# A change to a kernel

A Trainium2 kernel in raw Bass. Each change is traced through the code before it is run; then its result is given, and at the end why.

## The inputs

From the reference program:

~~~python
kernel_name = 'mk_xattn_ffn_d4_seqx_r8_81bec6'
~~~

The reference program's inputs, by name, type and shape:

~~~text
x: float32 [32, 128, 128]
ctx_1024: float32 [32, 128, 128]
fside_Bx16_0: float32 [32, 16]
mask_BxS2_if0: int32 [32, 128]
L0_xattn_w_q: float32 [128, 128]
L0_xattn_b_q: float32 [128]
L0_xattn_w_k: float32 [128, 128]
L0_xattn_b_k: float32 [128]
L0_xattn_w_v: float32 [128, 128]
L0_xattn_b_v: float32 [128]
L0_xattn_w_out: float32 [128, 128]
L0_xattn_b_out: float32 [128]
L0_ffn_w_freq_real: float32 [128, 128]
L0_ffn_w_freq_imag: float32 [128, 128]
L0_ffn_bias: float32 [128]
L1_xattn_Wk: float32 [128, 128]
L1_xattn_bk: float32 [128]
L1_xattn_Wv: float32 [128, 128]
L1_xattn_bv: float32 [128]
L1_xattn_Wq: float32 [128, 128]
L1_xattn_bq: float32 [128]
L1_xattn_Woff: float32 [80, 128]
L1_xattn_boff: float32 [80]
L1_xattn_Wo: float32 [128, 128]
L1_xattn_bo: float32 [128]
L1_ffn_gate_w: float32 [8, 128]
L1_ffn_w_up: float32 [8, 384, 128]
L1_ffn_w_down: float32 [8, 128, 192]
L1_ffn_sg_gate: float32 [192, 128]
L1_ffn_sg_up: float32 [192, 128]
L1_ffn_sg_down: float32 [128, 192]
L2_xattn_ln1_w: float32 [128]
L2_xattn_ln1_b: float32 [128]
L2_xattn_ln2_w: float32 [128]
L2_xattn_ln2_b: float32 [128]
L2_xattn_Wq: float32 [128, 1024]
L2_xattn_Wkv: float32 [128, 2048]
L2_xattn_Wout: float32 [1024, 128]
L2_ffn_router_w: float32 [128, 8]
L2_ffn_router_b: float32 [8]
L2_ffn_w1: float32 [8, 128, 1024]
L2_ffn_w2: float32 [8, 512, 128]
L3_xattn_Wq: float32 [128, 128]
L3_xattn_bq: float32 [128]
L3_xattn_Wk: float32 [128, 128]
L3_xattn_bk: float32 [128]
L3_ffn_gate_w: float32 [64, 128]
L3_ffn_gate_bias: float32 [64]
L3_ffn_Wg: float32 [64, 88, 128]
L3_ffn_Wu: float32 [64, 88, 128]
L3_ffn_Wd: float32 [64, 128, 88]
L3_ffn_Sg: float32 [176, 128]
L3_ffn_Su: float32 [176, 128]
L3_ffn_Sd: float32 [128, 176]
~~~

## The kernel

This version passes the check below. Parts that the changes do not touch are left out, as marked.

~~~python
from contextlib import ExitStack
import numpy as np
import concourse.bass as bass
from concourse import mybir
F32 = mybir.dt.float32
BF16 = mybir.dt.bfloat16
I32 = mybir.dt.int32
U16 = mybir.dt.uint16
U32 = mybir.dt.uint32
ALU = mybir.AluOpType
ACT = mybir.ActivationFunctionType
X = mybir.AxisListType.X
ds = bass.ds
P = 128
B = 32
GB = 4
G = B // GB
GT = GB * P
# ... lines 19 to 21 left out
H = 16
# ... lines 23 to 26 left out
    def __init__(self, sem, per, earlier=0):
        self.sem, self.per, self.credit = sem, per, per + 1 + earlier
    def at(self, g, n):
        return g * self.per + (self.credit + n)
# ... lines 31 to 39 left out
def run_sequences(eng, step, chain=None, links=0):
    c = lambda g: (Chain(eng, chain, g, links),) if chain else ()
    with eng.Fori(0, G - 1) as g:
        cs = c(g)
        for b in range(1, GB + 1):
            step(g, b, *cs)
    cs = c(G - 1)
    for b in range(1, GB):
        step(G - 1, b, *cs)
def more(g, b):
    return not isinstance(g, int) or g * GB + b < B
# ... lines 51 to 62 left out
    def take(self, n, dt=F32):
        words = n if dt == F32 else (n + 1) // 2
        assert self.used + words <= self.words, (self.used, words, self.words)
        at = self.words - self.used - words if self.from_end else self.used
        v = self.tensor[:, at:at + words]
        self.used += words
        return v if dt == F32 else v.bitcast(dt)
# ... lines 70 to 74 left out
        self.bank = [self.psum[:, i * 512:(i + 1) * 512] for i in range(8)]
# ... lines 76 to 89 left out
    def shared_counter(self, name, per, loops, credit=CREDIT):
        if name not in self.shared_sems:
            self.shared_sems[name] = [self.sem(name), 0]
            if credit:
                self.credits.append(Counter(self.shared_sems[name][0], credit - 1))
        entry = self.shared_sems[name]
        c = Counter(entry[0], per)
        c.credit = credit + entry[1]
        entry[1] += per * loops
        return c
def take_stats(core, b):
    return core.nc.vector.bn_stats(core.ln_stat[:, ds(b * 6, 6)], core.x[:, ds(b * P, P)]).then_inc(core.ln_sems[0], 1)
def layernorm(core, src, start, dst_t, t_scale=None, t_bias=None, taken=False, twice=False, buffers=None):
# ... lines 103 to 113 left out
    st = stat.rearrange("p (b s) -> p b s", s=6)
# ... lines 115 to 124 left out
    def dve_moments(v):
        v.wait_ge(stats_done, (n + 1) * B)
        nc.vector.tensor_tensor(mean, st[:, :, 1], st[:, :, 4], ALU.add).then_inc(chain, 1)
        nc.vector.tensor_tensor(delta, st[:, :, 1], st[:, :, 4], ALU.subtract).then_inc(chain, 1)
        nc.vector.tensor_tensor(dev, st[:, :, 2], st[:, :, 5], ALU.add).then_inc(chain, 1)
# ... lines 130 to 164 left out
    def act(a):
        with a.Fori(0, G) as g:
            for half in range(2):
                a.wait_ge(turned.sem, turned.at(g, half + 1))
                out = dst_t[:, ds(g * GT + half * 2 * P, 2 * P)]
                if t_scale is None:
                    ins = nc.scalar.activation(out, core.bank[half][:, 0:2 * P], ACT.Copy)
                else:
                    ins = nc.scalar.activation(out, core.bank[half][:, 0:2 * P], ACT.Identity,
                                               bias=t_bias, scale=t_scale)
                ins.then_inc(copied.sem, 1)
    return dict(dve=dve, dve_stats=dve_stats, dve_moments=dve_moments, dve_normalise=dve_normalise,
                pool=pool, pe=pe, act=act), (copied.sem, copied.at(G, 0))
def stage_attention0(core, arena, start):
    nc, d, bank = core.nc, core.dram, core.bank
    DH, QUADS = P // H, H // GB
    SCALE = 1.0 / DH ** 0.5
    xnT, ctxT, x = core.xnT, core.ctxT, core.x
# ... lines 183 to 189 stand in the diff
    vm = arena.take(GB * H * 40)
    ones = arena.take(P)
    nm = arena.take(2 * H)
    nm2 = [arena.take(P, BF16) for _ in range(2)]
    nmT = [arena.take(P, BF16) for _ in range(2)]
    pT = [arena.take(GT) for _ in range(2 * QUADS)]
    rsum = arena.take(P)
    aoT = arena.take(P)
    w_in = core.sem("a0_w_in")
# ... lines 199 to 205 stand in the diff
    mx = core.shared_counter("att_mx", GB * QUADS, G)
    nms = core.shared_counter("att_nms", GB, G)
    nmt = core.shared_counter("att_nmt", GB, G)
    nmc = core.shared_counter("att_nmc", GB, G)
    st = core.shared_counter("att_st", GB * QUADS, G)
    ex = core.shared_counter("att_ex", GB * QUADS, G)
    av = core.shared_counter("att_av", GB, G)
    aon = core.shared_counter("att_aon", GB, G)
# ... lines 214 to 216 left out
    def load(s):
        s.dma_start(w, d["a0_w"]).then_inc(w_in, 16)
        s.dma_start(bqk, d["a0_bqk"]).then_inc(w_in, 16)
        s.dma_start(core.bias_all, d["bias_rows"]).then_inc(w_in, 16)
        s.dma_start(core.bf16_all.bitcast(U16), d["consts_bf16"]).then_inc(w_in, 16)
        s.dma_start(ctxT[:, :], d["ctxT"]).then_inc(w_in, 16)
    def pool(p):
        nc.gpsimd.memset(vm, 0.0).then_inc(ones_set, 1)
        nc.gpsimd.memset(ones, 0.0).then_inc(ones_set, 1)
        p.wait_ge(ones_set, 2)
        for r in range(4):
# ... lines 228 to 246 stand in the diff
    def dve(v):
# ... lines 248 to 253 stand in the diff
            for t in range(QUADS):
                nc.vector.tensor_reduce(n[:, t * 4:t * 4 + 4], bank[t][:, :].rearrange("p (h k) -> p h k", h=4),
                                        X, ALU.max, negate=True).then_inc(mx.sem, 1)
        def split_max(g, b, c):
            n = nm[:, b % 2 * H:b % 2 * H + H]
            v.wait_ge(nmt.sem, nmt.at(g, b - 1))
            v.wait_ge(mx.sem, mx.at(g, (b + 1) * QUADS))
            parts = nm2[b % 2].rearrange("p (j s h) -> p j s h", s=2, h=H)
            every = n.unsqueeze(1).to_broadcast([P, 4, H])
            c.link(nc.vector.tensor_copy(parts[:, :, 0, :], every))
            nc.vector.tensor_tensor(parts[:, :, 1, :], every, parts[:, :, 0, :], ALU.subtract).then_inc(nms.sem, 1)
# ... lines 265 to 267 left out
            v.wait_ge(yd.sem, yd.at(g, b))
            nc.vector.tensor_tensor(aoT, bank[6][:, 0:P], rsum, ALU.mult).then_inc(aon.sem, 1)
        def update(g, b):
            v.wait_ge(yd.sem, yd.at(g, b + 1))
            xs = x[:, ds((g * GB + b) * P, P)]
            nc.vector.tensor_tensor(xs, xs, bank[6][:, 2 * P:3 * P], ALU.add).then_inc(xd.sem, 1)
        def stats(g, b):
            v.wait_ge(xd.sem, xd.at(g, b + 1))
            take_stats(core, g * GB + b)
# ... lines 277 to 289 stand in the diff
        step(0, 0, c)
        run_sequences(v, step, chain, c.n)
        normalise(G - 1, GB - 1, Chain(v, chain, G - 1, chain.per - 1))
        update(G - 1, GB - 1)
        stats(G - 1, GB - 1)
    def pe(t):
        fns["pe"](t)
        t.wait_ge(w_in, 80)
        t.wait_ge(ln_sem, ln_n)
        def rows(j):
# ... lines 300 to 306 stand in the diff
                    ins = nc.tensor.matmul(bank[j][:, r * P:(r + 1) * P], qm[b % GB][rows(j), r * P:(r + 1) * P],
                                           kT[rows(j), b % GB * P:(b % GB + 1) * P], start=True, stop=True)
                    if r == 3:
                        ins.then_inc(nat.sem, 1)
        def turn_max(g, b):
# ... lines 312 to 318 stand in the diff
            quads = (2 * pair, 2 * pair + 1)
            for q in quads:
                nc.tensor.matmul(bank[4 + q % 2], kT[rows(q), b % GB * P:(b % GB + 1) * P], qm[b % GB][rows(q), :],
                                 start=True, stop=False)
            for r in range(4):
                for q in quads:
                    h = q * 4 + r
                    ins = nc.tensor.matmul(bank[4 + q % 2][:, r * P:(r + 1) * P],
                                           core.sel_head[rows(q), h * P:(h + 1) * P], nmT[b % 2][rows(q), :],
                                           start=False, stop=r == 3)
                    if r == 3:
                        ins.then_inc(st.sem, 1)
        def weigh(g, b):
            t.wait_ge(ex.sem, ex.at(g, (b + 1) * QUADS))
            t.wait_ge(ones_set, 6)
            t.wait_ge(aon.sem, aon.at(g, b))
            t.wait_ge(xd.sem, xd.at(g, b))
            for part in range(2):
                for r in range(4):
                    for q in range(QUADS):
                        weights = ones[:, r * 32:(r + 1) * 32] if part else \
                            vm[:, (b % GB * QUADS + q) * 160 + r * 32:(b % GB * QUADS + q) * 160 + (r + 1) * 32]
                        ins = nc.tensor.matmul(bank[6][rows(q), part * P:(part + 1) * P], weights,
                                               pT[b % 2 * QUADS + q][:, r * P:(r + 1) * P], start=r == 0, stop=r == 3)
            ins.then_inc(av.sem, 1)
        def project_out(g, b):
            t.wait_ge(aon.sem, aon.at(g, b + 1))
            nc.tensor.matmul(bank[6][:, 2 * P:3 * P], aoT, wo, start=True, stop=False)
            nc.tensor.matmul(bank[6][:, 2 * P:3 * P], core.ones_row, core.bias["a0_out"], start=False, stop=True) \
# ... lines 348 to 354 stand in the diff
            t.wait_ge(ct.sem, ct.at(g, b + 1))
            nc.tensor.matmul(bank[7][:, 3 * P:4 * P], cT[:, b % GB * P:(b % GB + 1) * P], wv, start=True, stop=False)
            nc.tensor.matmul(bank[7][:, 3 * P:4 * P], core.ones_row, core.bias["a0_v"], start=False, stop=True) \
# ... lines 358 to 383 stand in the diff
        a.wait_ge(ones_set, 6)
        def copy_max(g, b):
            a.wait_ge(nmt.sem, nmt.at(g, b + 1))
            a.wait_ge(st.sem, st.at(g, (b - 1) * QUADS))
            nc.scalar.activation(nmT[b % 2], bank[7][:, 0:P // 2].bitcast(BF16), ACT.Copy).then_inc(nmc.sem, 1)
        def exps(g, b, pair):
            a.wait_ge(st.sem, st.at(g, b * QUADS + 2 * pair + 2))
            for q in (2 * pair, 2 * pair + 1):
                a.wait_ge(av.sem, av.at(g, b - 1))
                nc.scalar.activation(pT[b % 2 * QUADS + q], bank[4 + q % 2], ACT.Exp, scale=SCALE).then_inc(ex.sem, 1)
        def copy_qkv(g, b):
# ... lines 395 to 403 stand in the diff
            nc.scalar.activation(out, bank[7][:, 3 * P:4 * P].rearrange("p (h e) -> p h e", h=H), ACT.Copy).then_inc(qkv.sem, 1)
        def step(g, b):
            exps(g, b, 0)
            copy_qkv(g, b + 2)
            exps(g, b, 1)
            if more(g, b + 1):
                copy_max(g, b + 1)
        copy_qkv(0, 0)
# ... lines 412 to 414 left out
        run_sequences(a, step)
    return dict(load=load, pool=pool, dve=dve, pe=pe, act=act), [(xd.sem, xd.at(G, 0))]
def stage_fourier_ffn(core, arena, start):
    nc, d, bank = core.nc, core.dram, core.bank
# ... lines 419 to 423 left out
    xT = arena.take(GT)
    fns, ln_done = layernorm(core, x, start, dst_t=xnT, taken=True)
    w_in = core.sem("f0_w_in")
# ... lines 427 to 432 left out
    def pool(p):
        fns["pool"](p)
        p.wait_ge(*ln_done)
        with p.Fori(0, G) as g:
            for half in range(2):
                p.wait_ge(yd.sem, yd.at(g, half - 1))
                nc.gpsimd.tensor_copy(xT[:, half * 2 * P:(half + 1) * 2 * P],
                                      xnT[:, ds(g * GT + half * 2 * P, 2 * P)]).then_inc(ct.sem, 1)
    def pe(t):
# ... lines 442 to 451 left out
        with t.Fori(0, G) as g:
            for half in range(2):
                t.wait_ge(ct.sem, ct.at(g, half + 1))
                t.wait_ge(xd.sem, xd.at(g, half - 1))
                for b in range(2):
                    out = bank[2 + half][:, b * P:(b + 1) * P]
                    nc.tensor.matmul(out, xT[:, (half * 2 + b) * P:(half * 2 + b + 1) * P], m, start=True, stop=False)
                    ins = nc.tensor.matmul(out, core.ones_row, core.bias["ffn0"], start=False, stop=True)
# ... lines 460 to 466 left out
    def dve(v):
        fns["dve"](v)
        with v.Fori(0, G) as g:
            for half in range(2):
                v.wait_ge(yd.sem, yd.at(g, half + 1))
                xs = x[:, ds(g * GT + half * 2 * P, 2 * P)]
# ... lines 473 to 477 left out
def run_lagged(step, eng, chain=None, links=0):
    c = lambda g: (Chain(eng, chain, g, links),) if chain else ()
    with eng.Fori(0, G - 2) as g:
        cs = c(g)
        for b in range(2, GB + 2):
            step(g, b, *cs)
        assert not chain or cs[0].n == links + chain.per, (cs[0].n, links, chain.per)
    cs = c(G - 2)
    for b in range(2, 2 * GB + 2):
        step(G - 2, b, *cs)
def stage_attention1(core, arena, start):
    nc, d, bank = core.nc, core.dram, core.bank
    x, xnT, ctxT = core.x, core.xnT, core.ctxT
    NK, DH = 5, P // H
# ... lines 492 to 504 left out
    qpT, qn = arena.take(GT), arena.take(GT)
    cT = arena.take(GT)
# ... lines 507 to 510 left out
    kvs = [arena.take(3 * GT, BF16) for _ in range(2)]
# ... lines 512 to 521 left out
    w_in, set_, pre = core.sem("a1_w_in"), core.sem("a1_set"), core.sem("a1_pre")
# ... lines 523 to 569 left out
    def pool(p):
        for sem, n in start:
# ... lines 572 to 583 left out
        def split_kv(g, b):
            p.wait_ge(kvd.sem, kvd.at(g, b + 1))
            k4 = parts(b)
            nc.gpsimd.tensor_tensor(k4[:, 1, 0], kvr, ones[:, 0:1].to_broadcast([P, 2 * P]), ALU.mult).then_inc(kvl.sem, 1)
            p.wait_ge(kvl.sem, kvl.at(g, 2 * b + 1))
            nc.gpsimd.tensor_tensor(k4[:, 2, 0], kvr, k4[:, 1, 0], ALU.subtract).then_inc(kvl.sem, 1)
        def step(g, b):
            if more(g, b + 2):
                turn_in(g, b + 2)
            if more(g, b + 1):
                split_kv(g, b + 1)
# ... lines 595 to 599 left out
        run_lagged(step, p)
# ... lines 601 to 607 left out
    def pe(t):
# ... lines 609 to 615 left out
        def project_q(g, b):
            nc.tensor.matmul(bank[6], wq, xnT[:, ds((g * GB + b) * P, GT)], start=True, stop=True).then_inc(qpj.sem, 1)
        def offsets(g, b):
            t.wait_ge(qpc.sem, qpc.at(g, b // GB + 1))
            for i in range(GB):
                out = bank[6][:, i * R:(i + 1) * R]
                nc.tensor.matmul(out, qpT[:, i * P:(i + 1) * P], woff, start=True, stop=False)
                ins = nc.tensor.matmul(out, core.ones_row, core.bias["a1_off"], start=False, stop=True)
# ... lines 624 to 629 left out
        def project_kv(g, b):
# ... lines 631 to 633 left out
            nc.tensor.matmul(out, core.ones_row, core.bias["a1_kv"], start=False, stop=True).then_inc(kvp.sem, 1)
# ... lines 635 to 671 left out
        def project_out(g, b):
            t.wait_ge(cxc.sem, cxc.at(g, b + 1))
            nc.tensor.matmul(bank[7][:, P:2 * P], cxT, wo, start=True, stop=False)
            nc.tensor.matmul(bank[7][:, P:2 * P], core.ones_row, core.bias["a1_out"], start=False, stop=True) \
                .then_inc(yd.sem, 1)
        def step(g, b):
            if not more(g, b):
                t.wait_ge(xd.sem, xd.at(g, b - 2))
                turn_ctx(g, b - 2)
                project_out(g, b - 2)
                return
            for m in range(OCTS):
                n = b * OCTS + m
                if more(g, (n + 2) // OCTS):
                    places(g, n + 2)
                sample(g, n)
                if m == 1 and more(g, b + 1):
                    t.wait_ge(offr.sem, offr.at(g, (b + 2) // GB + 1) if more(g, b + 2) else offr.at(G, 0))
                    t.wait_ge(qnc.sem, qnc.at(g, (b + 1) // 2 + 1))
                    project_kv(g, b + 1)
                if m == 1 and b >= 2:
                    turn_ctx(g, b - 2)
                if m == 3 and b >= 2:
                    project_out(g, b - 2)
                if m == 4 and b % GB == 1 and more(g, b + 3):
                    t.wait_ge(kvd.sem, kvd.at(g, b + 2))
                    project_q(g, b + 3)
                if m == 4 and b % 2 == 0 and more(g, b + 2):
                    t.wait_ge(kvd.sem, kvd.at(g, b + 2))
                    turn_q(g, b + 2)
                if m == 5 and more(g, b + 1):
                    t.wait_ge(xd.sem, xd.at(g, b - 1))
                    turn_rows(g, b + 1)
                if m == 6 and b % GB == 1 and more(g, b + 3):
                    offsets(g, b + 3)
# ... lines 707 to 717 left out
        run_lagged(step, t)
    def act(a):
# ... lines 720 to 722 left out
        def copy_q(g, b):
            a.wait_ge(qpj.sem, qpj.at(g, b // GB + 1))
            nc.scalar.activation(qpT, bank[6], ACT.Identity, bias=bq).then_inc(qpc.sem, 1)
# ... lines 726 to 756 left out
        def step(g, b):
            if not more(g, b):
                if more(g, b - 1):
                    copy_values(g, b - 1, NK - 1)
                    exps(g, b - 1)
                copy_ctx(g, b - 2)
                return
            for m in range(OCTS):
                if m not in DVE_OCTS:
                    onehot(g, b * OCTS + m)
                if m == 1 and b:
                    copy_values(g, b - 1, NK - 1)
                if m == 3 and b >= 2:
                    copy_ctx(g, b - 2)
                if m == 3 and b:
                    exps(g, b - 1)
                if m in (3, 5, 7, 9):
                    copy_values(g, b, (m - 3) // 2)
                if m == 4 and more(g, b + 1):
                    high_part(g, b + 1)
                if m == 6 and b % GB == 1 and more(g, b + 3):
                    copy_q(g, b + 3)
                if m == 6 and b % 2 == 0 and more(g, b + 2):
                    copy_qn(g, b + 2)
                if m == 7 and more(g, b + 1):
                    copy_rows(g, b + 1)
# ... lines 783 to 788 left out
        run_lagged(step, a)
    def dve(v):
# ... lines 791 to 804 left out
        def spread(row, g, b):
            return row[:, ds(g * GB + b, GB)].unsqueeze(2).to_broadcast([P, GB, R])
        def wrap_turns(g, b, c):
            v.wait_ge(off.sem, off.at(g, b // GB + 1))
            nc.vector.tensor_tensor(v3(t_), v3(bank[6][:, 0:GB * R]),
                                    ref.unsqueeze(1).to_broadcast([P, GB, R]), ALU.add).then_inc(offr.sem, 1)
            v.wait_ge(offr.sem, offr.at(g, b // GB + 1))
            c.link(nc.vector.tensor_tensor(t_, t_, token.to_broadcast([P, GB * R]), ALU.add))
# ... lines 813 to 849 left out
        def key_products(g, b, k):
# ... lines 851 to 856 left out
            nc.vector.tensor_tensor(prod[:, k * 2 * P:(k + 1) * 2 * P].rearrange("p (i h e) -> p i h e", i=2, h=H), g4,
                                    q4.unsqueeze(1).to_broadcast([P, 2, H, DH]), ALU.mult).then_inc(kp.sem, 1)
        def scores(g, b, ch):
# ... lines 860 to 867 left out
            nc.vector.tensor_tensor(s3, s3, mxs.unsqueeze(1).to_broadcast([P, NK, H]), ALU.subtract) \
                .then_inc(scd.sem, 1)
        def weights(g, b, ch):
# ... lines 871 to 873 left out
            ch.link(nc.vector.scalar_tensor_tensor(by_head(pw), by_head(ee), 0.5,
                                                   sm.unsqueeze(1).to_broadcast([P, NK, H]), ALU.mult, ALU.mult))
            at = b % GB * 2 * R
            nc.vector.tensor_tensor(aw.rearrange("p (k i h) -> p k i h", i=2, h=H),
                                    w01[:, at:at + 2 * R].rearrange("p (k i h) -> p k i h", i=2, h=H),
                                    by_head(pw).unsqueeze(2).to_broadcast([P, NK, 2, H]), ALU.mult) \
                .then_inc(awd.sem, 1)
        def weigh_values(g, b):
            v.wait_ge(awd.sem, awd.at(g, b + 1))
            v.wait_ge(gc.sem, gc.at(g, (b + 1) * NK))
            nc.vector.tensor_tensor(pv.rearrange("p (r e) -> p r e", e=DH),
                                    gv[b % 2].rearrange("p (r e) -> p r e", e=DH),
                                    aw.unsqueeze(2).to_broadcast([P, 2 * R, DH]), ALU.mult).then_inc(vpd.sem, 1)
# ... lines 887 to 895 left out
        def step(g, b, c):
            if b and more(g, b - 1):
                key_products(g, b - 1, NK - 1)
                scores(g, b - 1, c)
            if not more(g, b):
                if more(g, b - 1):
                    weights(g, b - 1, c)
                    weigh_values(g, b - 1)
                update(g, b - 2)
                if more(g, b - 1):
                    sum_values(g, b - 1)
                return
            key_products(g, b, 0)
            if more(g, b + 1):
                rest_part(g, b + 1)
            if b:
                weights(g, b - 1, c)
            for m in DVE_OCTS[0:1]:
                onehot(g, b * OCTS + m)
            if b >= 2:
                update(g, b - 2)
            if b % GB == 3 and more(g, b + 1):
                place_rows(g, b + 1, c)
            key_products(g, b, 1)
            if b:
                weigh_values(g, b - 1)
            if b % GB == 2 and more(g, b + 2):
                wrap_rest(g, b + 2, c)
            key_products(g, b, 2)
            if b:
                sum_values(g, b - 1)
            for m in DVE_OCTS[1:2]:
                onehot(g, b * OCTS + m)
            if b % GB == 2 and more(g, b + 2):
                wrap_last(g, b + 2, c)
            key_products(g, b, 3)
            if b % GB == 0:
                cell_weights(g, b, c)
            if b % GB == 1 and more(g, b + 3):
                wrap_turns(g, b + 3, c)
            if b % GB == 2 and more(g, b + 2):
                cells(g, b + 2, c)
# ... lines 938 to 946 left out
        run_lagged(step, v, chain, c.n)
    return dict(load=load, sp=sp, pool=pool, dve=dve, pe=pe, act=act), [(xd.sem, xd.at(G, 0))]
def stage_attention2(core, arena, start):
    nc, d, bank = core.nc, core.dram, core.bank
    x, xnT = core.x, core.xnT
    DH = 64
    TILES = H * DH // P
# ... lines 954 to 959 left out
    qT = arena.take(TILES * GT)
    kT = arena.take(TILES * GT)
    cT = arena.take(GT)
# ... lines 963 to 965 left out
    pT = [[arena.take(GT) for _ in range(2)] for _ in range(2)]
# ... lines 967 to 969 left out
    def columns(t, b):
        return slice(t * GT + b % GB * P, t * GT + (b % GB + 1) * P)
    def heads(b, half, part):
        at = b % 2 * H + half * 8 + part * 4
        return slice(at, at + 4)
    def probs_of(b, half, part):
        at = (half * 2 + part) * GT
        return probs[b % 2][:, at:at + GT]
    w_in, ctx_in, gain_set = (core.sem(f"a2_{n}") for n in ("w_in", "ctx_in", "gain_set"))
    ln_x, x_done = layernorm(core, x, start, dst_t=xnT, t_scale=lnp[:, 2:3], t_bias=lnp[:, 3:4], taken=True, twice=True)
    ln_ctx, ctx_done = layernorm(core, nat_buf, [(ctx_in, 16), (w_in, 48)] + start, dst_t=cnT,
                                 t_scale=lnp[:, 0:1], t_bias=lnp[:, 1:2],
                                 buffers=(qT[:, 0:6 * B], qT[:, 6 * B:10 * B], qT[:, 10 * B:11 * B]))
# ... lines 983 to 986 left out
    vc = core.shared_counter("att_qkv", 2 * GB, G)
# ... lines 988 to 1004 left out
    def pool(p):
# ... lines 1006 to 1011 left out
        def normalise(g, b, half):
            p.wait_ge(inv.sem, inv.at(g, 2 * b + half + 1))
            rows3 = probs[b % 2][:, half * 2 * GT:(half + 1) * 2 * GT].rearrange("p (h k) -> p h k", k=P)
            at = b % 2 * H + half * 8
            nc.gpsimd.tensor_tensor(rows3, rows3, share[:, at:at + 8].unsqueeze(2).to_broadcast([P, 8, P]),
                                    ALU.mult).then_inc(norm.sem, 1)
        def step(g, b):
            normalise(g, b, 1)
            if more(g, b + 2):
                turn_in(g, b + 2)
            if more(g, b + 1):
                normalise(g, b + 1, 0)
# ... lines 1024 to 1027 left out
        run_sequences(p, step)
    def dve(v):
# ... lines 1030 to 1039 left out
        def scale_q(g, b, half):
            v.wait_ge(pj.sem, pj.at(g, 4 * b + (Q1 if half else Q0) + 1))
            for i in range(4):
                t = half * 4 + i
                col = (g * GB + b) * TILES + t
                at = t * GT + b % GB * P
                ins = nc.vector.tensor_scalar(qT[:, at:at + P], proj_bank[0][:, i * P:(i + 1) * P], gain[:, ds(col, 1)],
# ... lines 1047 to 1067 left out
        def step(g, b):
            if more(g, b + 1):
                row_max(g, b + 1, 0)
            invert(g, b, 1)
            copy_turned(g, b, 0)
            if more(g, b + 2):
                scale_q(g, b + 2, 0)
            if b:
                update(g, b - 1)
            if more(g, b + 1):
                invert(g, b + 1, 0)
            copy_turned(g, b, 1)
            if more(g, b + 1):
                row_max(g, b + 1, 1)
            if more(g, b + 2):
                scale_q(g, b + 2, 1)
# ... lines 1084 to 1091 left out
        run_sequences(v, step)
        update(G - 1, GB - 1)
    def pe(t):
# ... lines 1095 to 1099 left out
        def natural(g, b, half):
# ... lines 1101 to 1103 left out
            for i in range(4):
                at = columns(half * 4 + i, b)
                for part in range(2):
                    ins = nc.tensor.matmul(nat_bank[part][:, i * P:(i + 1) * P], qT[rows(part), at], kT[rows(part), at],
# ... lines 1108 to 1132 left out
        def project_v(g, b, half, queries):
# ... lines 1134 to 1138 left out
            nc.tensor.matmul(proj_bank[half], cT[:, b % GB * P:(b % GB + 1) * P], wv[:, half * GT:(half + 1) * GT],
                             start=True, stop=True).then_inc(vp.sem, 1)
        def weigh(g, b, half):
            t.wait_ge(pc.sem, pc.at(g, 4 * b + 2 * half + 2))
            t.wait_ge(vc.sem, vc.at(g, 2 * b + 2))
            t.wait_ge(aon.sem, aon.at(g, 2 * b + half))
            for i in range(4):
                for part in range(2):
                    at = b % GB * H * DH + (2 * (half * 4 + i) + part) * DH
                    ins = nc.tensor.matmul(bank[4][rows(part), i * P:(i + 1) * P], v_rows[:, at:at + DH],
                                           pT[half][part][:, i * P:(i + 1) * P], start=True, stop=True)
            ins.then_inc(av.sem, 1)
        def project_out(g, b):
            t.wait_ge(aon.sem, aon.at(g, 2 * b + 2))
            t.wait_ge(xd.sem, xd.at(g, b))
            for k in range(TILES):
                ins = nc.tensor.matmul(bank[7][:, 0:P], aoT[:, k * P:(k + 1) * P], wo[:, k * P:(k + 1) * P],
                                       start=k == 0, stop=k == TILES - 1)
            ins.then_inc(yd.sem, 1)
        def step(g, b):
            if more(g, b + 1):
                natural(g, b + 1, 0)
            turn(g, b, 0)
            if b:
                project_out(g, b - 1)
            if more(g, b + 2):
                project(g, b + 2, Q0, b + 1)
                project(g, b + 2, K0, b + 1)
            weigh(g, b, 0)
            turn(g, b, 1)
            if more(g, b + 1):
                natural(g, b + 1, 1)
            if more(g, b + 2):
                project(g, b + 2, Q1, b + 1)
                project(g, b + 2, K1, b + 1)
            weigh(g, b, 1)
            if more(g, b + 1):
                for half in range(2):
                    project_v(g, b + 1, half, b + 3 if more(g, b + 2) else 0)
# ... lines 1178 to 1186 left out
        run_sequences(t, step)
        project_out(G - 1, GB - 1)
    def act(a):
# ... lines 1190 to 1192 left out
        def copy_k(g, b, half):
            a.wait_ge(pj.sem, pj.at(g, 4 * b + (K1 if half else K0) + 1))
            out = kT.rearrange("p (t b k) -> p t b k", b=GB, k=P)[:, half * 4:half * 4 + 4, b % GB, :]
            nc.scalar.activation(out, proj_bank[1].rearrange("p (t k) -> p t k", k=P), ACT.Copy).then_inc(kc.sem, 1)
        def copy_v(g, b, half):
            a.wait_ge(vp.sem, vp.at(g, 2 * b + half + 1))
            at = b % GB * H * DH + half * GT
            nc.scalar.activation(v_rows[:, at:at + GT], proj_bank[half], ACT.Copy).then_inc(vc.sem, 1)
        def exps(g, b, half):
            a.wait_ge(mx.sem, mx.at(g, 2 * b + half + 1))
            a.wait_ge(tp.sem, tp.at(g, 4 * (b - 2) + 2 * half + 2))
            for part in range(2):
                cols = heads(b, half, part)
                for i in range(4):
                    ins = nc.scalar.activation(probs_of(b, half, part)[:, i * P:(i + 1) * P],
                                               nat_bank[part][:, i * P:(i + 1) * P], ACT.Exp,
                                               bias=nm[:, cols.start + i:cols.start + i + 1],
                                               accum_out=total[:, cols.start + i:cols.start + i + 1])
            ins.then_inc(ex.sem, 1)
        def copy_out(g, b, half):
            a.wait_ge(av.sem, av.at(g, 2 * b + half + 1))
            a.wait_ge(yd.sem, yd.at(g, b))
            nc.scalar.activation(aoT[:, half * GT:(half + 1) * GT], bank[4], ACT.Copy).then_inc(aon.sem, 1)
        def step(g, b):
            if b:
                copy_out(g, b - 1, 1)
            if more(g, b + 1):
                exps(g, b + 1, 0)
            if more(g, b + 2):
                copy_k(g, b + 2, 0)
            copy_out(g, b, 0)
            if more(g, b + 1):
                exps(g, b + 1, 1)
            if more(g, b + 2):
                copy_k(g, b + 2, 1)
            if more(g, b + 1):
                copy_v(g, b + 1, 0)
                copy_v(g, b + 1, 1)
# ... lines 1231 to 1239 left out
        run_sequences(a, step)
        copy_out(G - 1, GB - 1, 1)
    return dict(load=load, pool=pool, dve=dve, pe=pe, act=act), [(xd.sem, xd.at(G, 0))]
def attention3(core, arena, start):
    nc, d, bank = core.nc, core.dram, core.bank
    x, xnT, ctxT = core.x, core.xnT, core.ctxT
    C1 = P + 1
    w, bqk = arena.take(2 * P), arena.take(2)
    ctxa = arena.take(B * C1)
    qT, kT, pT = arena.take(GT), arena.take(GT), arena.take(GT)
# ... lines 1250 to 1252 left out
    w_in, set_ = core.sem("a3_w_in"), core.sem("a3_set")
# ... lines 1254 to 1258 left out
    nmc = core.shared_counter("att_nmc", 1, G)
    st = core.shared_counter("att_st", 1, G)
# ... lines 1261 to 1264 left out
    def load(s):
        s.dma_start(w, d["a3_w"]).then_inc(w_in, 16)
        s.dma_start(bqk, d["a3_bqk"]).then_inc(w_in, 16)
# ... lines 1268 to 1270 left out
        for sem, n in start:
# ... lines 1272 to 1280 left out
    def pe_scores(t, g):
        t.wait_ge(pc.sem, pc.at(g, 0))
        nc.tensor.matmul(bank[0], w[:, 0:P], xnT[:, ds(g * GT, GT)], start=True, stop=True).then_inc(pj.sem, 1)
        nc.tensor.matmul(bank[1], w[:, P:2 * P], ctxT[:, ds(g * GT, GT)], start=True, stop=True) \
# ... lines 1285 to 1287 left out
        for b in range(GB):
            cols = slice(b * P, (b + 1) * P)
            ins = nc.tensor.matmul(bank[2][:, cols], qT[:, cols], kT[:, cols], start=True, stop=True)
        ins.then_inc(nat.sem, 1)
    def pe_values(t, g):
# ... lines 1293 to 1297 left out
        t.wait_ge(nmc.sem, nmc.at(g, 1))
        for b in range(GB):
            cols = slice(b * P, (b + 1) * P)
            nc.tensor.matmul(bank[4][:, cols], kT[:, cols], qT[:, cols], start=True, stop=False)
            ins = nc.tensor.matmul(bank[4][:, cols], core.sel_head[:, 0:P], nmT[:, cols], start=False, stop=True)
        ins.then_inc(st.sem, 1)
# ... lines 1304 to 1314 left out
    def act_scores(a, g):
        a.wait_ge(st.sem, st.at(g, 0))
        for i, dst in enumerate((qT, kT)):
            a.wait_ge(pj.sem, pj.at(g, i + 1))
            nc.scalar.activation(dst, bank[i], ACT.Identity, bias=bqk[:, i:i + 1]).then_inc(pc.sem, 1)
    def act_values(a, g):
        a.wait_ge(nmt.sem, nmt.at(g, 1))
        nc.scalar.activation(nmT, bank[3].bitcast(BF16)[:, 0:GT], ACT.Copy).then_inc(nmc.sem, 1)
        a.wait_ge(st.sem, st.at(g, 1))
# ... lines 1324 to 1349 left out
class Router:
    def __init__(self, core, arena, tag, experts, links, steps, group):
        self.group = group
        self.core, self.e, self.steps = core, experts, steps
# ... lines 1354 to 1367 left out
    def largest(self, c, sel, values, threshold, k, e):
        nc = self.core.nc
        v3 = lambda a: a[:, 0:self.group * e].rearrange("p (b e) -> p b e", e=e)
        thr = threshold.unsqueeze(2).to_broadcast([P, self.group, e])
# ... lines 1372 to 1378 left out
        c.link(nc.vector.tensor_tensor(v3(self.cum), v3(self.cum), left.unsqueeze(2).to_broadcast([P, self.group, e]),
# ... lines 1380 to 1382 left out
class Top2Softmax(Router):
# ... lines 1384 to 1386 left out
    def dve(self, v, g, psum):
# ... lines 1388 to 1400 left out
        bc = lambda a: a.unsqueeze(2).to_broadcast([P, self.group, 8])
# ... lines 1402 to 1413 left out
class Top1Softmax(Router):
# ... lines 1415 to 1417 left out
    def dve(self, v, g, psum):
# ... lines 1419 to 1421 left out
        bc = lambda a: a.unsqueeze(2).to_broadcast([P, self.group, 8])
# ... lines 1423 to 1439 left out
class GroupedTop8(Router):
    def __init__(self, core, arena, tag, group):
        super().__init__(core, arena, tag, 64, 24, 1, group)
        self.bias, self.reset8 = arena.take(64), arena.take(self.group * 8)
        self.groups = arena.take(self.group * 8 * 2)
        self.mask = self.eq
    def dve(self, v, g, psum):
# ... lines 1447 to 1452 left out
        c.link(nc.vector.tensor_tensor(v3(choice), v3(score), self.bias.unsqueeze(1).to_broadcast([P, self.group, 64]),
# ... lines 1454 to 1465 left out
        c.link(nc.vector.tensor_tensor(v8(masked), v8(choice), gsel.unsqueeze(2).to_broadcast([P, self.group * 8, 8]),
# ... lines 1467 to 1478 left out
        c.link(nc.vector.tensor_tensor(v3(sel), v3(sel), total.unsqueeze(2).to_broadcast([P, self.group, 64]), ALU.mult))
# ... lines 1480 to 1485 left out
def stage_experts(tag, make_router, experts, top_k, shared, width, rows, quads, router_bias=None, before=None, group=GB):
    TILES = -(-(B * P * top_k + experts * (P - 1)) // P)
    TILES = -(-TILES // (4 * quads)) * 4 * quads
# ... lines 1489 to 1501 left out
    def stage(core, arena, start):
        nc, d, bank = core.nc, core.dram, core.bank
# ... lines 1504 to 1521 left out
        scratch = arena.take(n_bufs * GT)
        bufs = [scratch[:, i * GT:(i + 1) * GT] for i in range(n_bufs)]
# ... lines 1524 to 1547 left out
        w_in, experts_in = core.sem(f"{tag}_w_in"), core.sem(f"{tag}_experts_in")
# ... lines 1549 to 1594 left out
        slots = [xnT[:, i * GT:(i + 1) * GT] for i in range(8)]
# ... lines 1596 to 1607 left out
        def load(s):
# ... lines 1609 to 1616 left out
            if own_scores:
                s.dma_start(router.bias, d[f"{tag}_bias"]).then_inc(w_in, 16)
# ... lines 1619 to 1708 left out
        def pe(t):
# ... lines 1710 to 1712 left out
            def shared_part(g, u):
                for k in range(2):
# ... lines 1715 to 1717 left out
                    nc.tensor.matmul(bank[u % 2 * 2 + k][0:rows, :], up[:, col:col + rows],
                                     xnT[:, ds(g * GT, GT)], start=True, stop=True).then_inc(ud.sem, 1)
# ... lines 1720 to 1730 left out
            def rank(g):
                t.wait_ge(rt.sem, rt.at(g, 1))
                nc.tensor.matmul(bank[7][:, 0:N], core.earlier_b, chosen, start=True, stop=False, skip_group_check=True)
                for b in range(group):
                    later = group - b
                    ins = nc.tensor.matmul(
                        bank[7][:, (b + 1) * experts:N + experts].rearrange("p (n e) -> p n e", e=experts), core.ones_b,
                        chosen[:, b * experts:(b + 1) * experts].unsqueeze(1).to_broadcast([P, later, experts]),
                        start=False, stop=b == group - 1, skip_group_check=True)
                ins.then_inc(rk.sem, 1)
            def score(g):
# ... lines 1742 to 1747 left out
                for b in range(group):
                    out = logits[:, b * experts:(b + 1) * experts]
                    ins = nc.tensor.matmul(out, xT[:, b * P:(b + 1) * P], gate_w, start=True, stop=router_bias is None)
                    if router_bias:
                        ins = nc.tensor.matmul(out, core.ones_row, core.bias[router_bias], start=False, stop=True)
# ... lines 1753 to 1833 left out
            def step(g, u, first=False, last=False):
                if not (last and u == UNITS - 1):
                    up_products(g, u + 1)
                if u % S == 0 and not (last and u // S + AHEAD >= quads):
                    turn_x(g, u // S + AHEAD)
                turn_hidden(g, u)
                if not first:
                    down_products(g, u - 1)
# ... lines 1842 to 1848 left out
        def act(a):
# ... lines 1850 to 1862 left out
            def stage_rows(g, first_of_all=False):
                for i in range(2):
# ... lines 1865 to 1867 left out
                    nc.scalar.activation(
                        staged[i].rearrange("p (b k d) -> p b k d", b=HALF, k=top_k)[:, :, :, 0:P],
                        xn[:, i * HALF * P:(i + 1) * HALF * P].rearrange("p (b d) -> p b d", d=P).unsqueeze(2)
                        .to_broadcast([P, HALF, top_k, P]), ACT.Copy).then_inc(xl[i].sem, 1)
# ... lines 1872 to 1910 left out
            def step(g, u, first=False, last=False):
                if not (last and u == UNITS - 1):
                    silu(g, u + 1)
                if u % S == 0 and not (last and u // S + AHEAD >= quads):
                    copy_x(g, u // S + AHEAD)
                if not first and u % S == 0:
                    weigh_y(g, u // S - 1)
# ... lines 1918 to 1933 left out
        def dve(v):
# ... lines 1935 to 1940 left out
            st = stat.rearrange("p (b s) -> p b s", s=6)
            def spread(g):
# ... lines 1943 to 1950 left out
                nc.vector.tensor_tensor(mean, st[:, :, 1], st[:, :, 4], ALU.add)
                nc.vector.tensor_tensor(delta, st[:, :, 1], st[:, :, 4], ALU.subtract)
                c.link(nc.vector.tensor_tensor(dev, st[:, :, 2], st[:, :, 5], ALU.add))
# ... lines 1954 to 1973 left out
            def add_shared(g, e):
                v.wait_ge(yd.sem, yd.at(g, e + 1))
                v.wait_ge(xd.sem, xd.at(g, e))
                xs_ = x[:, ds(g * GT, GT)]
# ... lines 1978 to 1982 left out
            def rank(g):
                c = Chain(v, ranks, g)
                v.wait_ge(rk.sem, rk.at(g, 1))
                c.link(nc.vector.tensor_tensor(be(key), be(bank[7][:, 0:N]),
                                               carry.unsqueeze(1).to_broadcast([P, group, experts]), ALU.add))
# ... lines 1988 to 1996 left out
                for b in range(group):
                    ins = nc.vector.tensor_tensor(
                        found4[:, b], key[:, b * experts:(b + 1) * experts].unsqueeze(1).to_broadcast(pairs[:1] + pairs[2:]),
                        best3[:, b, :].unsqueeze(2).to_broadcast(pairs[:1] + pairs[2:]), ALU.is_equal)
                c.link(ins)
                for b in range(group):
                    ins = nc.vector.tensor_tensor(
                        found4[:, b], found4[:, b],
                        router.comb[:, b * experts:(b + 1) * experts].unsqueeze(1).to_broadcast(pairs[:1] + pairs[2:]),
# ... lines 2006 to 2046 left out
            over_cols = lambda a_: a_.unsqueeze(1).to_broadcast(shape)
            ended, here = (router.scratch[:, i * COLS * experts:(i + 1) * COLS * experts]
                           .rearrange("p (c e) -> p c e", e=experts) for i in range(2))
            ids = tile_id[:, 0:COLS].unsqueeze(2).to_broadcast(shape)
# ... lines 2051 to 2086 left out
            def step(g, u, first=False, last=False):
                v.wait_ge(ht.sem, ht.at(g, u + 1))
                v.wait_ge(dn.sem, dn.at(g, u - 1))
                nc.vector.tensor_copy(hTs[u % 2][0:rows], bank[6 + u % 2][0:rows, :]).then_inc(hc.sem, 1)
                if not (last and u == UNITS - 1):
                    hidden(g, u + 1)
                if u % S == S - 1 and not (last and u // S + AHEAD >= quads):
                    tags(g, u // S + AHEAD)
# ... lines 2095 to 2119 left out
BIAS_ROWS = {"a0_v": P, "a0_out": P, "ffn0": P, "a1_kv": 2 * P, "a1_off": 80, "a1_out": P, "router2": 8}
CONSTS = {"ident": P, "ones_row": P, "ones_row_cut": P, "head_mask": H, "neg_half": B,
          "dft_cos": P, "dft_sin": P, "dft_msin": P}
def build(nc, d, out, last_stage):
    with ExitStack() as ctx:
        core = Core(nc, ctx, d)
        core.x = core.sb("x", B * P)
        core.ctxT = core.sb("ctxT", B * P)
        core.xnT = core.sb("xnT", B * P)
        core.ln_stat, core.ln_moments = core.sb("ln_stat", 6 * B)[:, :], core.sb("ln_moments", 4 * B)[:, :]
        core.ln_rstd, core.ln_xn = core.sb("ln_rstd", B)[:, :], core.sb("ln_xn", GT)
        consts = core.sb("consts", sum(CONSTS.values()))
        at = 0
# ... lines 2133 to 2135 left out
        core.held = core.sem("held")
        core.ident, core.ones_row = core.const["ident"], core.const["ones_row"]
        core.head_mask, core.neg_half = core.const["head_mask"], core.const["neg_half"]
        bias = core.sb("bias_rows", sum(BIAS_ROWS.values()))
        core.bias, at = {}, 0
        for name, n in BIAS_ROWS.items():
            core.bias[name] = bias[:, at:at + n]
            at += n
        cb = core.sb("consts_bf16", 3 * P + H * P, BF16)
        core.bias_all, core.bf16_all = bias[:, :], cb[:, :]
        core.ident_b, core.sel_head = cb[:, 0:P], cb[:, P:P + H * P]
        core.earlier_b, core.ones_b = cb[:, P + H * P:2 * P + H * P], cb[:, 2 * P + H * P:3 * P + H * P]
# ... lines 2148 to 2158 left out
        def _(s):
# ... lines 2160 to 2164 left out
            for i, st in enumerate(stages):
# ... lines 2166 to 2169 left out
                if "sp" in st:
                    st["sp"](s)
# ... lines 2172 to 2176 left out
        def _(t):
            for st in stages:
                st["pe"](t)
        @block.scalar
        def _(a):
            for st in stages:
                st["act"](a)
        @block.vector
        def _(v):
            for st in stages:
                st["dve"](v)
        @block.gpsimd
        def _(p):
            for st in stages:
                st["pool"](p)
# ... lines 2192 to 2197 left out
    cut = row0.copy()
# ... lines 2199 to 2297 left out
~~~

## The check

Each version is built for the chip and then run in the instruction-level simulator with its race detector on. The run must end, and the outputs must be finite and agree with the reference within bounds. A version can fail by a data race, a semaphore race, a deadlock, NaN or inf, wrong values, a read of memory that it has not written, or a refusal by the build. The simulator fills memory that was never written with NaN and refuses most reads of bytes that still belong to an earlier tile.

## Change 1, to the kernel above

~~~diff
--- before.py
+++ after.py
@@ -183,7 +183,7 @@
     w = arena.take(4 * P)
     wq, wk, wv, wo = (w[:, i * P:(i + 1) * P] for i in range(4))
     bqk = arena.take(2)
-    qT, kT = arena.take(GT), arena.take(GT)
+    kT = arena.take(GT)
     qm = [arena.take(GT) for _ in range(GB)]
     row_mask = arena.take(4)
     cT = arena.take(GB * P)
@@ -199,7 +199,7 @@
     ones_set, masks_set = core.sem("a0_ones_set"), core.sem("a0_masks_set")
     fns, (ln_sem, ln_n) = layernorm(core, x, start, dst_t=xnT)
     proj = core.shared_counter("att_proj", GB, G)
-    qkv = core.shared_counter("att_qkv", 3 * GB, G)
+    qkv = core.shared_counter("att_qkv", 2 * GB, G)
     ct = core.shared_counter("att_ct", GB, G)
     qm_p = core.shared_counter("att_qm_p", GB, G)
     nat = core.shared_counter("att_nat", GB * QUADS, G)
@@ -228,19 +228,12 @@
             nc.gpsimd.memset(ones[:, r * 40:r * 40 + DH], 1.0).then_inc(ones_set, 1)
         fns["pool"](p)
         p.wait_ge(w_in, 80)
-        p.wait_ge(masks_set, 1)
         def prepare(g, b):
             if not more(g, b):
                 return
             p.wait_ge(proj.sem, proj.at(g, b - GB + 1))
             nc.gpsimd.tensor_copy(cT[:, b % GB * P:(b % GB + 1) * P], ctxT[:, ds((g * GB + b) * P, P)]) \
                 .then_inc(ct.sem, 1)
-            p.wait_ge(qkv.sem, qkv.at(g, 3 * b + 1))
-            p.wait_ge(st.sem, st.at(g, (b - GB + 1) * QUADS))
-            nc.gpsimd.tensor_tensor(
-                qm[b % GB].rearrange("p (r q) -> p r q", r=4),
-                qT[:, b % GB * P:(b % GB + 1) * P].unsqueeze(1).to_broadcast([P, 4, P]),
-                row_mask.unsqueeze(2).to_broadcast([P, 4, P]), ALU.mult).then_inc(qm_p.sem, 1)
         with p.Fori(0, G) as g:
             for b in range(GB):
                 prepare(g, b)
@@ -248,6 +241,12 @@
         fns["dve"](v)
         nc.vector.tensor_reduce(row_mask, core.head_mask.rearrange("p (j r) -> p r j", r=4), X, ALU.add) \
             .then_inc(masks_set, 1)
+        def mask_queries(g, b):
+            v.wait_ge(qkv.sem, qkv.at(g, 2 * b + 2))
+            v.wait_ge(st.sem, st.at(g, (b - GB + 1) * QUADS))
+            nc.vector.scalar_tensor_tensor(
+                qm[b % GB].rearrange("p (r q) -> p r q", r=4), bank[7][:, P:2 * P].unsqueeze(1).to_broadcast([P, 4, P]),
+                bqk[:, 0:1], row_mask.unsqueeze(2).to_broadcast([P, 4, P]), ALU.add, ALU.mult).then_inc(qm_p.sem, 1)
         def row_max(g, b):
             n = nm[:, b % 2 * H:b % 2 * H + H]
             v.wait_ge(nat.sem, nat.at(g, (b + 1) * QUADS))
@@ -277,13 +276,18 @@
         def step(g, b, c):
             if more(g, b + 1):
                 row_max(g, b + 1)
+            if more(g, b + 1):
+                split_max(g, b + 1, c)
+            if more(g, b + 2):
+                mask_queries(g, b + 2)
             if b:
                 normalise(g, b - 1, c)
-            if more(g, b + 1):
-                split_max(g, b + 1, c)
-            if b:
                 update(g, b - 1)
                 stats(g, b - 1)
+        v.wait_ge(w_in, 80)
+        v.wait_ge(masks_set, 1)
+        mask_queries(0, 0)
+        mask_queries(0, 1)
         c = Chain(v, chain, 0)
         row_max(0, 0)
         split_max(0, 0, c)
@@ -300,7 +304,7 @@
             return slice(j * 32, (j + 1) * 32)
         def natural(g, b):
             t.wait_ge(qm_p.sem, qm_p.at(g, b + 1))
-            t.wait_ge(qkv.sem, qkv.at(g, 3 * b + 3))
+            t.wait_ge(qkv.sem, qkv.at(g, 2 * b + 2))
             t.wait_ge(mx.sem, mx.at(g, b * QUADS))
             for r in range(4):
                 for j in range(QUADS):
@@ -312,7 +316,8 @@
             t.wait_ge(nms.sem, nms.at(g, b + 1))
             t.wait_ge(nmc.sem, nmc.at(g, b))
             if more(g, b + 1):
-                t.wait_ge(qkv.sem, qkv.at(g, 3 * (b + 2)))
+                t.wait_ge(qkv.sem, qkv.at(g, 2 * (b + 2)))
+                t.wait_ge(qm_p.sem, qm_p.at(g, b + 2))
             nc.tensor.transpose(bank[7][:, 0:P // 2].bitcast(BF16), nm2[b % 2], core.ident_b).then_inc(nmt.sem, 1)
         def turned_scores(g, b, pair):
             t.wait_ge(ex.sem, ex.at(g, b * QUADS + pair * 2))
@@ -348,7 +353,8 @@
                 .then_inc(yd.sem, 1)
         def project(g, b):
             t.wait_ge(nmc.sem, nmc.at(g, b - 1))
-            t.wait_ge(qkv.sem, qkv.at(g, 3 * b))
+            t.wait_ge(qkv.sem, qkv.at(g, 2 * b))
+            t.wait_ge(qm_p.sem, qm_p.at(g, b))
             at = ds((g * GB + b) * P, P)
             nc.tensor.matmul(bank[7][:, P:2 * P], wq, xnT[:, at], start=True, stop=True)
             nc.tensor.matmul(bank[7][:, 2 * P:3 * P], wk, ctxT[:, at], start=True, stop=True)
@@ -358,26 +364,27 @@
                 .then_inc(proj.sem, 1)
         def step(g, b):
             t.wait_ge(nmc.sem, nmc.at(g, b + 1))
-            turned_scores(g, b, 0)
+            if more(g, b):
+                turned_scores(g, b, 0)
+            if b >= 2:
+                project_out(g, b - 2)
             if more(g, b + 1):
                 natural(g, b + 1)
-            if b:
-                weigh(g, b - 1)
             if more(g, b + 2):
                 project(g, b + 2)
-            turned_scores(g, b, 1)
+            if more(g, b):
+                turned_scores(g, b, 1)
+            if b and more(g, b - 1):
+                weigh(g, b - 1)
             if more(g, b + 1):
                 turn_max(g, b + 1)
-            if b:
-                project_out(g, b - 1)
         project(0, 0)
         project(0, 1)
         natural(0, 0)
         turn_max(0, 0)
         step(0, 0)
-        run_sequences(t, step)
-        weigh(G - 1, GB - 1)
-        project_out(G - 1, GB - 1)
+        step(0, 1)
+        run_lagged(step, t)
     def act(a):
         fns["act"](a)
         a.wait_ge(w_in, 80)
@@ -395,9 +402,8 @@
             if not more(g, b):
                 return
             a.wait_ge(proj.sem, proj.at(g, b + 1))
-            a.wait_ge(qm_p.sem, qm_p.at(g, b - GB + 1))
+            a.wait_ge(st.sem, st.at(g, (b - GB + 1) * QUADS))
             slot = slice(b % GB * P, (b % GB + 1) * P)
-            nc.scalar.activation(qT[:, slot], bank[7][:, P:2 * P], ACT.Identity, bias=bqk[:, 0:1]).then_inc(qkv.sem, 1)
             nc.scalar.activation(kT[:, slot], bank[7][:, 2 * P:3 * P], ACT.Identity, bias=bqk[:, 1:2]) \
                 .then_inc(qkv.sem, 1)
             out = vm[:, b % GB * H * 40:(b % GB + 1) * H * 40].rearrange("p (h n) -> p h n", n=40)[:, :, 0:DH]
~~~

### Trace

1. Hunks in order.
   - Arena: `qT` goes; `kT` and the four `qm` tiles stay.
   - `att_qkv` goes from 3*GB to 2*GB increments per trip.
   - Pool loses the qm product, and with it the waits on `masks_set`, `qkv` and `st`.
   - DVE gains `mask_queries`, which reads bank 7 columns P:2P, `bqk` and `row_mask`, writes `qm`, and increments `qm_p`.
   - DVE `step` now runs split_max and mask_queries ahead of normalise; the prologue adds the `w_in` and `masks_set` waits and two masks.
   - PE `natural`, `turn_max` and `project` use the new qkv counts; the last two gain `qm_p` waits.
   - PE `step` delays project_out to b-2, guards turned_scores and weigh, and runs through `run_lagged`, with no tail calls.
   - ACT drops the qT copy and waits on `st` instead of `qm_p`.

2. Is the new DVE instruction legal? `scalar_tensor_tensor` takes bank 7 (PSUM) as its one PSUM tensor, `row_mask` (SBUF) as the other tensor, and `bqk[:, 0:1]` as a pointer scalar. The Trainium skill's PSUM page allows a VectorE instruction at most one tensor input from PSUM, so this is within the rule. `bqk` is covered by `v.wait_ge(w_in, 80)`, and `row_mask` by `v.wait_ge(masks_set, 1)`. Both precede `mask_queries(0, 0)`.

3. Do the qkv counts agree? ACT now increments twice per block: kT, then vm. `mask_queries` waits 2*b+2, which is both copies of block b. `natural` waits the same. `project(b)` waits 2*b, all copies of earlier blocks. `turn_max(b)` waits 2*(b+2), the copies through block b+1. All consistent.

4. Can bank 7 be touched by two engines at once?
   - The mask starts after both ACT copies of that block.
   - `project(b)` waits `qm_p.at(g, b)`, so masks 0..b-1 have read their columns before they are overwritten.
   - `turn_max(b)` waits `qm_p.at(g, b + 2)`, so mask b+1 is finished before the transpose writes.
   - `copy_max` follows that transpose through nmt.
   These waits order the masks against the bank's other users.

5. Are `qm` and `kT` slots overwritten too early? Slot b%4 was last used by block b-4. Both writers wait `st.at(g, (b - GB + 1) * QUADS)`, which counts every turned score through block b-4. `natural(b-4)` precedes those matmuls on PE, whose matmuls complete in program order. The slots are free.

6. Does the new order interlock in a middle trip, say block 10?
   - DVE step 9 runs row_max(10), split_max(10), mask(11), normalise(8), update(8).
   - PE step 9 issues project(11), weigh(8), turn_max(10). turn_max(10) needs nms 11 and qm_p 12; both come from DVE before normalise(8).
   - ACT then makes nmc 11, so PE step 10 starts, does turned_scores(10, 0) and project_out(8). DVE's update(8) waits for yd 9, which that gives.
   - weigh(9) in PE step 10 needs aon 9 and xd 9, from normalise(8) and update(8). No cycle there.

7. Bank 6 and `aoT`: project_out(8) waits aon 9, normalise(9) waits av 10 and yd 9, and weigh(9) waits xd 9. Reads and writes alternate under these waits.

8. Start: PE runs project(0), project(1), natural(0), turn_max(0), step(0, 0), step(0, 1). project(1) needs qkv 2 and qm_p 1; mask(0, 0) supplies the latter. turn_max(0) needs qkv 4 and qm_p 2, hence copies of block 1 and `mask_queries(0, 1)`, which is issued before row_max(0, 0). The ACT prologue after `copy_qkv(0, 0)` is left out and its text is not among the changes. step(0, 1) issues weigh(0) and no project_out, as guarded.

9. End: which steps does `run_lagged` issue? `with eng.Fori(0, G - 2)` covers g 0..5 with b 2..5, blocks 2..25. Then `for b in range(2, 2 * GB + 2): step(G - 2, b)` gives g = 6, b = 2..9, blocks 26..33. There are B = 32 blocks, so blocks 32 and 33 are drain steps, meant for project_out(30), weigh(31) and project_out(31).

10. Are the drain steps' waits met? The guards cover turned_scores, natural, project, turn_max and weigh. The first line of `step` is unchanged and has no guard: `t.wait_ge(nmc.sem, nmc.at(g, b + 1))`. At (6, 8) it asks for 6*4 + 9 = 33 increments beyond the starting credit; at (6, 9), 34.

11. Who increments `nmc`? Only `copy_max`, once per block, ending `.then_inc(nmc.sem, 1)`. It runs under `if more(g, b + 1)` for later blocks, so its last block is 31 and its total 32. The credit does not hide one: `shared_counter` adds `Counter(..., credit - 1)`, whose own credit is `credit`, and `at` adds that same amount. The previous last PE step, block 31, waited for 32, matching this total.

12. Could a later stage supply number 33? `attention3` shares `att_nmc`, but its `act_values` first waits `nmt.at(g, 1)`, a transpose from PE. PE is still in stage 0 and in order. This stage also ends on `xd.at(G, 0)`, needing update(31), which waits yd 32. yd reaches only 30, because project_out(30) and project_out(31) sit behind the stuck wait.

13. What else stops with it? DVE in its step for block 31 runs normalise(30), since weigh(30) was issued in PE step 31, then update(30) waits yd 31 for ever. ACT can finish this stage and then needs PE. Pool likewise reaches the next layernorm and waits. No printed path raises nmc.

14. Weighing: operand legality, counts, bank 7 and slot reuse closed on quoted waits, and the middle trips progress. The unguarded nmc wait in PE step (6, 8) asks for 33 where 32 arrive, on every schedule. The forecast is a deadlock at the drain of this first attention, with no earlier fault found.

Verdict before the run: it deadlocks (chance of passing: 4 in 100).

### Result

The version deadlocked.

~~~text
DeadlockException: Deadlock detected!
simulate(): machine quiescent with 16 timeline(s) still parked — deadlock:
  core 0 I-156: parked on SemWait { wait: SyncWait { sync_type: semaphore, id: 127, ant_name: Some("att_xd"), wait_mode: sem_ge_imm, wait_value: Some(161), wait_reg: None }, receive_overhead_ns: 0 }
  core 0 I-19543: parked on SemWait { wait: SyncWait { sync_type: semaphore, id: 126, ant_name: Some("att_yd"), wait_mode: sem_ge_imm, wait_value: Some(160), wait_reg: None }, receive_overhead_ns: 7 }
  core 0 I-25811: parked on SemWait { wait: SyncWait { sync_type: semaphore, id: 101, ant_name: Some("ln_var"), wait_mode: sem_ge_imm, wait_value: Some(2), wait_reg: None }, receive_overhead_ns: 35 }
[cut]
~~~

## Trying a fix

Step 10 found this fault. Of the printed lines, att_yd 160 fits update(30), its 31st count over credit 129; att_xd 161 fits xd.at(G, 0). Both fall short behind PE's wait; ln_var 2 is likely the next layernorm. The rest is cut. Only drain steps must skip the nmc wait.

~~~diff
--- before.py
+++ after.py
@@ -364,6 +364,6 @@
                 .then_inc(proj.sem, 1)
         def step(g, b):
-            t.wait_ge(nmc.sem, nmc.at(g, b + 1))
             if more(g, b):
+                t.wait_ge(nmc.sem, nmc.at(g, b + 1))
                 turned_scores(g, b, 0)
             if b >= 2:
~~~

Blocks 0 to 31 keep their waits. At 32, project_out(30) waits aon 31 and frees update(30), and weigh(31) then finds xd 31; at 33, project_out(31) waits aon 32 from the DVE tail. Neither call reads nmT or bank 7, so the skipped wait protected nothing there, and all totals stay equal. The remaining risk is a race or wrong value that the stop hid in later stages or left-out lines. Chance of passing: 90 in 100.

The patched version passed the check.

The run confirms that the drain steps complete once they skip the wait and that later stages still agree with the reference; it was not made on a chip. The patch cures the fault and gives up neither overlap nor part of the change. The credit of 129 and the reading of `ln_var` rest on left-out lines, so the pass does not settle them.

## Why change 1 failed

The rule comes from the code: a wait above the total that its producers can reach never ends. Before the change `run_sequences` stopped PE at block 31, and `weigh` and `project_out` for the last block stood after the loop, outside `step` and its `nmc` wait. A chip would hang too (not run), since the Trainium skill's page on debugging hangs lists unsatisfiable semaphore waits as a cause.

The trace in hindsight. The forecast was right, and by the true cause. Steps 9 to 11 decided it, and they hold when recounted. Step 13's wait of `update(30)` agrees with the first run's message if the credit is 129.

Some claims rest on left-out lines: step 7's "av 10", step 11's block-0 `copy_max`, and step 13's Pool waiting in the next layernorm. The pass of the patched version, which differs from the failing one only in that wait, settles for the check the doubts closed in steps 2 to 8.

To carry over. When a loop gains drain steps past the last block, recompute every wait that still runs at those indices, whether bare or under a guard that lets the step through, and compare it with the total its producer can reach.
